# Swin block in raw Bass: residual loads released from the projection adds, and the front layernorm (statistics, centring, roots, scaling) moved earlier in each batch

A Trainium2 kernel in raw Bass, reviewed for correctness before it was run.

## The reference

~~~python
import numpy as np
import jax
import jax.numpy as jnp
def _softmax(x, axis=-1):
    return jax.nn.softmax(x, axis=axis)
def _gelu(x):
    return jax.nn.gelu(x, approximate=True)
def _silu(x):
    return jax.nn.silu(x)
def _sigmoid(x):
    return jax.nn.sigmoid(x)
def _layernorm(x, axis=-1, eps=1e-05):
    m = jnp.mean(x, axis=axis, keepdims=True)
    v = jnp.var(x, axis=axis, keepdims=True)
    return (x - m) / jnp.sqrt(v + eps)
def _scatter_add(tgt, idx, src, axis=0):
    return tgt.at[idx].add(src)
def _segment_sum(src, seg, n):
    return jax.ops.segment_sum(src, seg, n)
kernel_name = 'mk_conv_seq_d1_conv_nhwc96_r2_b53883'
def setup_inputs(seed: int=0):
    np.random.seed(seed)
    _w = jnp.asarray
    def _rec_inputs():
        import jax
        import jax.numpy as jnp
        _gk = jax.random.key(seed)
        x = -0.0002221 + 1 * jax.random.normal(jax.random.fold_in(_gk, 1), (4, 128, 128, 48), jnp.float32)
        return x
    x = _rec_inputs()
    def _L0_conv_setup():
        import jax, jax.numpy as jnp
        import numpy as np
        B, H, W, C = (4, 128, 128, 48)
        WIN = 8
        HEADS = 3
        HD = C // HEADS
        SCALE = HD ** (-0.5)
        N = WIN * WIN
        HID = 4 * C
        def _rel_pos_index(w):
            coords = np.stack(np.meshgrid(np.arange(w), np.arange(w), indexing='ij')).reshape(2, -1)
            rel = coords[:, :, None] - coords[:, None, :]
            rel = rel.transpose(1, 2, 0).astype(np.int64)
            rel[:, :, 0] += w - 1
            rel[:, :, 1] += w - 1
            rel[:, :, 0] *= 2 * w - 1
            return jnp.asarray(rel.sum(-1))
        REL_IDX = _rel_pos_index(WIN)
        def layernorm(x, g, b, eps=1e-05):
            mu = jnp.mean(x, -1, keepdims=True)
            var = jnp.mean(jnp.square(x - mu), -1, keepdims=True)
            return (x - mu) * jax.lax.rsqrt(var + eps) * g + b
        key = jax.random.key(seed)
        ks = jax.random.split(key, 8)
        s = 0.02
        return {'x': jax.random.normal(ks[0], (B, H, W, C), jnp.float32), 'norm1_g': jnp.ones((C,), jnp.float32), 'norm1_b': jnp.zeros((C,), jnp.float32), 'qkv_w': jax.random.normal(ks[1], (C, 3 * C), jnp.float32) * s, 'qkv_b': jnp.zeros((3 * C,), jnp.float32), 'proj_w': jax.random.normal(ks[2], (C, C), jnp.float32) * s, 'proj_b': jnp.zeros((C,), jnp.float32), 'rel_bias_table': jax.random.normal(ks[3], ((2 * WIN - 1) ** 2, HEADS), jnp.float32) * s, 'norm2_g': jnp.ones((C,), jnp.float32), 'norm2_b': jnp.zeros((C,), jnp.float32), 'fc1_w': jax.random.normal(ks[4], (C, HID), jnp.float32) * s, 'fc1_b': jnp.zeros((HID,), jnp.float32), 'fc2_w': jax.random.normal(ks[5], (HID, C), jnp.float32) * s, 'fc2_b': jnp.zeros((C,), jnp.float32)}
    _L0_conv_all = _L0_conv_setup()
    _L0_conv_in = {k: v for k, v in _L0_conv_all.items() if k in ('norm1_g', 'norm1_b', 'qkv_w', 'qkv_b', 'proj_w', 'proj_b', 'rel_bias_table', 'norm2_g', 'norm2_b', 'fc1_w', 'fc1_b', 'fc2_w', 'fc2_b')}
    del _L0_conv_all
    return {'x': x, 'L0_conv_norm1_g': _L0_conv_in['norm1_g'], 'L0_conv_norm1_b': _L0_conv_in['norm1_b'], 'L0_conv_qkv_w': _L0_conv_in['qkv_w'], 'L0_conv_qkv_b': _L0_conv_in['qkv_b'], 'L0_conv_proj_w': _L0_conv_in['proj_w'], 'L0_conv_proj_b': _L0_conv_in['proj_b'], 'L0_conv_rel_bias_table': _L0_conv_in['rel_bias_table'], 'L0_conv_norm2_g': _L0_conv_in['norm2_g'], 'L0_conv_norm2_b': _L0_conv_in['norm2_b'], 'L0_conv_fc1_w': _L0_conv_in['fc1_w'], 'L0_conv_fc1_b': _L0_conv_in['fc1_b'], 'L0_conv_fc2_w': _L0_conv_in['fc2_w'], 'L0_conv_fc2_b': _L0_conv_in['fc2_b']}
def reference(x, L0_conv_norm1_g, L0_conv_norm1_b, L0_conv_qkv_w, L0_conv_qkv_b, L0_conv_proj_w, L0_conv_proj_b, L0_conv_rel_bias_table, L0_conv_norm2_g, L0_conv_norm2_b, L0_conv_fc1_w, L0_conv_fc1_b, L0_conv_fc2_w, L0_conv_fc2_b):
    import jax
    import jax.numpy as jnp
    def _L0_conv_ref(x, norm1_g, norm1_b, qkv_w, qkv_b, proj_w, proj_b, rel_bias_table, norm2_g, norm2_b, fc1_w, fc1_b, fc2_w, fc2_b):
        import jax, jax.numpy as jnp
        import numpy as np
        B, H, W, C = (4, 128, 128, 48)
        WIN = 8
        HEADS = 3
        HD = C // HEADS
        SCALE = HD ** (-0.5)
        N = WIN * WIN
        HID = 4 * C
        def _rel_pos_index(w):
            coords = np.stack(np.meshgrid(np.arange(w), np.arange(w), indexing='ij')).reshape(2, -1)
            rel = coords[:, :, None] - coords[:, None, :]
            rel = rel.transpose(1, 2, 0).astype(np.int64)
            rel[:, :, 0] += w - 1
            rel[:, :, 1] += w - 1
            rel[:, :, 0] *= 2 * w - 1
            return jnp.asarray(rel.sum(-1))
        REL_IDX = _rel_pos_index(WIN)
        def layernorm(x, g, b, eps=1e-05):
            mu = jnp.mean(x, -1, keepdims=True)
            var = jnp.mean(jnp.square(x - mu), -1, keepdims=True)
            return (x - mu) * jax.lax.rsqrt(var + eps) * g + b
        shortcut = x
        h = layernorm(x, norm1_g, norm1_b)
        hw = h.reshape(B, H // WIN, WIN, W // WIN, WIN, C)
        hw = hw.transpose(0, 1, 3, 2, 4, 5).reshape(-1, N, C)
        Bw = hw.shape[0]
        qkv = hw @ qkv_w + qkv_b
        qkv = qkv.reshape(Bw, N, 3, HEADS, HD)
        q = jnp.transpose(qkv[:, :, 0], (0, 2, 1, 3))
        k = jnp.transpose(qkv[:, :, 1], (0, 2, 1, 3))
        v = jnp.transpose(qkv[:, :, 2], (0, 2, 1, 3))
        attn = jnp.einsum('bhnd,bhmd->bhnm', q * SCALE, k)
        bias = rel_bias_table[REL_IDX].transpose(2, 0, 1)
        attn = jax.nn.softmax(attn + bias[None], axis=-1)
        out = jnp.einsum('bhnm,bhmd->bhnd', attn, v)
        out = out.transpose(0, 2, 1, 3).reshape(Bw, N, C)
        out = out @ proj_w + proj_b
        out = out.reshape(B, H // WIN, W // WIN, WIN, WIN, C)
        out = out.transpose(0, 1, 3, 2, 4, 5).reshape(B, H, W, C)
        x = shortcut + out
        h2 = layernorm(x, norm2_g, norm2_b)
        mlp = jax.nn.gelu(h2 @ fc1_w + fc1_b, approximate=False) @ fc2_w + fc2_b
        return x + mlp
    def _gn(v, G=32, eps=1e-05):
        B_, H_, W_, C_ = v.shape
        g = v.reshape(B_, H_, W_, G, C_ // G)
        m = jnp.mean(g, axis=(1, 2, 4), keepdims=True)
        s = jnp.var(g, axis=(1, 2, 4), keepdims=True)
        return ((g - m) / jnp.sqrt(s + eps)).reshape(v.shape)
    def _ln_c(v, eps=1e-06):
        m = jnp.mean(v, axis=-1, keepdims=True)
        s = jnp.var(v, axis=-1, keepdims=True)
        return (v - m) / jnp.sqrt(s + eps)
    def _ln_t(v, eps=1e-05):
        m = jnp.mean(v, axis=-1, keepdims=True)
        s = jnp.var(v, axis=-1, keepdims=True)
        return (v - m) / jnp.sqrt(s + eps)
    def _to_tokens(v):
        B_, H_, W_, C_ = v.shape
        return v.reshape(B_, H_ * W_, C_)
    def _from_tokens(t, like):
        return t.reshape(like.shape)
    x = _L0_conv_ref(x, L0_conv_norm1_g, L0_conv_norm1_b, L0_conv_qkv_w, L0_conv_qkv_b, L0_conv_proj_w, L0_conv_proj_b, L0_conv_rel_bias_table, L0_conv_norm2_g, L0_conv_norm2_b, L0_conv_fc1_w, L0_conv_fc1_b, L0_conv_fc2_w, L0_conv_fc2_b)
    return x
_drawn_inputs = setup_inputs
def setup_inputs(seed=0):
    import zlib
    import numpy as np
    out = dict(_drawn_inputs(seed))
    spreads = {'L0_conv_norm1_g': (1.0, 0.6),
     'L0_conv_norm1_b': (0.0, 0.8),
     'L0_conv_qkv_b': (0.0, 0.715),
     'L0_conv_proj_b': (0.0, 0.1),
     'L0_conv_norm2_g': (1.0, 0.6),
     'L0_conv_norm2_b': (0.0, 0.8),
     'L0_conv_fc1_b': (0.0, 0.447),
     'L0_conv_fc2_b': (0.0, 0.1)}
    factors = {'L0_conv_qkv_w': 8.0,
     'L0_conv_proj_w': 5.56,
     'L0_conv_rel_bias_table': 8.0,
     'L0_conv_fc1_w': 2.78}
    for name, (base, spread) in spreads.items():
        noise = np.random.default_rng([zlib.crc32(name.encode()), seed]).standard_normal(out[name].shape)
        drawn = base * np.exp(spread * noise) if base else spread * noise
        out[name] = jnp.asarray(drawn.astype(out[name].dtype))
    for name, factor in factors.items():
        out[name] = (out[name] * factor).astype(out[name].dtype)
    return out
~~~

## The kernel before

This version passed the check below.

Parts that the change does not touch are left out, as marked.

~~~python
from contextlib import ExitStack
import numpy as np
import concourse.bass as bass
from concourse import mybir
from concourse.alu_op_type import AluOpType as ALU
F32 = mybir.dt.float32
F32R = mybir.dt.float32r
ACT = mybir.ActivationFunctionType
AX = mybir.AxisListType
IMAGES, H, W, C = 4, 128, 128, 48
WIN = 8
TOK = WIN * WIN
HEADS = 3
HD = C // HEADS
HID = 4 * C
SCALE = HD ** -0.5
EPS = 1e-5
STRIPES = IMAGES * H // WIN
BATCHES = STRIPES // 2
QUADS = 8
HALF = 4
C2 = 2 * C
ROW = 2 * WIN * C
REL = 2 * WIN - 1
TABLE = REL * REL
CHUNKS = 2 * HID // 128
MIX = 2 * 2 * HD + 2
UNITS = 4
GROUPS = 2 * WIN
PAD = 64
def swin_block(nc, x, n1g, n1b, qkvw, qkvb, projw, projb, table, n2g, n2b, w1, b1, w2, b2, out):
    with ExitStack() as ctx:
        def sb(name, shape, dtype=F32):
            return ctx.enter_context(nc.sbuf_tensor(name, shape, dtype))
        def ps(name):
            return ctx.enter_context(nc.psum_tensor(name, [128, 512], F32))
        def sem(name):
            return ctx.enter_context(nc.semaphore(name))
# ... lines 39 to 138 left out
        proj_mm = sem("proj_mm")
        x2_ok = sem("x2_ok")
        stats2_ok = sem("stats2_ok")
        normed2_ok = sem("normed2_ok")
# ... lines 143 to 153 left out
        QKV_DMAS, TABLE_DMAS, WEIGHT_DMAS = 6, WIN, 21
        SMALL_STEPS = 10
        FRONT_STEPS = 14
        def wait(eng, semaphore, count):
            if not (isinstance(count, int) and count <= 0):
                eng.wait_ge(semaphore, count)
        def batches(eng, body):
# ... lines 161 to 164 left out
        def front_batches(eng, body):
            body(0, True, False, True)
            with eng.Fori(1, BATCHES - 2) as n:
                body(n, False, False, True)
            body(BATCHES - 2, False, False, False)
            body(BATCHES - 1, False, True, False)
        def x2_batch(n):
            return x2[:, bass.ds(n * ROW, ROW)].rearrange("p (a j c) -> p a j c", a=2, j=WIN)
        def x2_half(n, half):
            return x2_batch(n)[:, :, HALF * half:HALF * half + HALF, :].rearrange("p a j c -> p j a c")
        def broadcast(ap, axis, count):
            shape = list(ap.shape)
            shape.insert(axis, count)
            return ap.unsqueeze(axis).to_broadcast(shape)
        def token_view(tokens, half):
            view = tokens.rearrange("c k (ai j) -> c j (k ai)", j=WIN)
            return view[:, HALF * half:HALF * half + HALF, :]
        block = ctx.enter_context(nc.Block())
        @block.sync
        def _(sp):
            def load_front(n):
                for k in range(QUADS):
                    sp.dma_start(x_in[2 * WIN * k:2 * WIN * k + 2 * WIN, :],
                                 x_front[2 * n + k // HALF, k % HALF]).then_inc(x_loaded, 16)
            for k in range(HALF):
                sp.dma_start(x_in[2 * WIN * k:2 * WIN * k + 2 * WIN, :], x_front[0, k]).then_inc(x_loaded, 16)
            sp.wait_ge(zeroed, 1)
            counts = {qkv_in: 0, table_in: 0, weights_in: 0}
            def load(dst, src, done):
                sp.dma_start(dst, src).then_inc(done, 16)
                counts[done] += 1
            def row(v):
                return v.rearrange("(o n) -> o n", o=1)
            def column(v):
                return v.rearrange("(n o) -> n o", o=1)
            def load_twice(dst, src, done):
                for b in range(2):
                    load(dst[C * b:C * b + C, :], src, done)
            load_twice(wqkv_in[:, :], qkvw, qkv_in)
            load_twice(gains[:, 0:1], column(n1g), qkv_in)
            load(shifts[0:C, C2:C2 + 1], column(n1b), qkv_in)
            load(bias_row[C2:C2 + 1, 0:3 * C], row(qkvb), qkv_in)
            for pi in range(WIN):
                load(pos_in[WIN * pi:WIN * pi + WIN, :, :], bass.AP(
                    table.tensor, REL * pi, [[1, WIN], [TABLE, HEADS], [1, REL * (WIN - 1) + WIN]]), table_in)
            for k in range(QUADS):
                sp.dma_start(x_second[2 * WIN * k:2 * WIN * k + 2 * WIN, :],
                             x_front[2 + k // HALF, k % HALF]).then_inc(second_loaded, 16)
            for a in range(2):
                at = PAD * a
                load(wfc1_in[at:at + C, :], w1, weights_in)
                load(wfc1_in[at + C:at + C + 1, :], row(b1), weights_in)
                load(fc1_gain[at:at + C, :], column(n2g), weights_in)
                load(fc1_shift[:, at + C:at + C + 1], column(n2b), weights_in)
            for h in range(HEADS):
                for a in range(2):
                    at = HD * (2 * h + a)
                    load(wproj[at:at + HD, C * a:C * a + C], projw[HD * h:HD * h + HD, :], weights_in)
            for b in range(2):
                load(wproj[C2:C2 + 1, C * b:C * b + C], row(projb), weights_in)
                at = HID * b
                while at < HID * (b + 1):
                    end = min(HID * (b + 1), (at // 128 + 1) * 128)
                    load(wfc2[at % 128:at % 128 + end - at, at // 128, C * b:C * b + C],
                         w2[at - HID * b:end - HID * b, :], weights_in)
                    at = end
            load(fc2_bias[:, :], row(b2).to_broadcast([128, C]), weights_in)
            assert tuple(counts.values()) == (QKV_DMAS, TABLE_DMAS, WEIGHT_DMAS), counts
            def body(n, more):
                if more:
                    sp.wait_ge(small_step, 10 if isinstance(n, int) else FRONT_STEPS * (n + 1) + 10)
                    load_front(n + 2)
                wait(sp, x2_ok, 2 * n)
                for s in range(2):
                    for a in range(2):
                        sp.dma_start(x2[64 * s:64 * s + 64, bass.ds(n * ROW + a * (ROW // 2), ROW // 2)],
                                     x_back[2 * n + s, a]).then_inc(res_loaded, 16)
            body(0, True)
            with sp.Fori(1, BATCHES - 2) as n:
                body(n, True)
            body(BATCHES - 2, False)
            body(BATCHES - 1, False)
            with sp.Fori(0, BATCHES) as n:
                sp.wait_ge(out_ok, 2 * n + 2)
                for s in range(2):
                    for a in range(2):
                        sp.dma_start(out_back[2 * n + s, a],
                                     x2[64 * s:64 * s + 64, bass.ds(n * ROW + a * (ROW // 2), ROW // 2)]
                                     ).then_inc(stored, 16)
            sp.wait_ge(stored, 64 * BATCHES)
        def norm_sums(pool, done, step):
            mean_even, mean_odd, sq_even, sq_odd = (stats[:, :, f] for f in (1, 4, 2, 5))
            total, gap, squares, gap2, mean, scaled, quarter, variance = (small[:, f, :] for f in range(8))
            pool.tensor_tensor(total, mean_even, mean_odd, ALU.add).then_inc(step, 1)
            pool.tensor_tensor(gap, mean_even, mean_odd, ALU.subtract).then_inc(step, 1)
            pool.tensor_tensor(squares, sq_even, sq_odd, ALU.add).then_inc(step, 1)
            pool.wait_ge(step, done + 3)
            pool.tensor_tensor(gap2, gap, gap, ALU.mult).then_inc(step, 1)
            pool.tensor_scalar(mean, total, 0.5, None, ALU.mult).then_inc(step, 1)
            pool.tensor_scalar(scaled, squares, 1.0 / C, EPS, ALU.mult, ALU.add).then_inc(step, 1)
            pool.wait_ge(step, done + 6)
            pool.tensor_tensor(quarter, gap2, fourth[:, :], ALU.mult).then_inc(step, 1)
            pool.wait_ge(step, done + 7)
            pool.tensor_tensor(variance, scaled, quarter, ALU.add).then_inc(step, 1)
        def centre(pool, source, groups, step):
            pool.tensor_tensor(centred[:, groups, :], source[:, groups, :], broadcast(small[:, 4, groups], 2, C),
                               ALU.subtract).then_inc(step, 1)
        def root(pool, groups, step):
            pool.tensor_tensor(rstd[:, groups], small[:, 7, groups], minus_half[:, groups], ALU.pow).then_inc(step, 1)
        def scale_half(pool, half, target):
            js = slice(HALF * half, HALF * half + HALF)
            return pool.tensor_tensor(
                target[:, :, js, :],
                centred[:, :, :].rearrange("p (w j) c -> p w j c", w=2)[:, :, js, :],
                broadcast(rstd[:, :].rearrange("p (w j) -> p w j", w=2)[:, :, js], 3, C), ALU.mult)
        @block.gpsimd
        def _(pool):
            pool.memset(wfc2[:, :, :], 0.0)
            pool.memset(wproj[0:C2, :], 0.0)
            pool.memset(wfc1_in[:, :], 0.0)
            pool.memset(fc1_gain[:, :], 1.0)
            pool.memset(fc1_shift[:, :], 0.0)
            pool.memset(shifts[:, :], 0.0).then_inc(zeroed, 1)
            pool.memset(ident[:, :], 0.0)
            pool.memset(flip[:, :, :], 0.0)
            pool.memset(minus_half[:, :], -0.5)
            pool.memset(fourth[:, :], 0.25)
            pool.memset(window_mask[:, :], 1.0)
            pool.memset(row_mask[:, :, :], SCALE).then_inc(pool_step, 1)
            pool.wait_ge(pool_step, 1)
            pool.affine_select(out=ident[:, :], in_=ident[:, :], compare_op=ALU.not_equal, fill=1.0,
                               base=0, pattern=[[-1, 128]], channel_multiplier=1)
            pool.affine_select(out=flip[:, :, :], in_=flip[:, :, :], compare_op=ALU.not_equal, fill=1.0,
                               base=1 - TOK, pattern=[[0, 2], [1, TOK]], channel_multiplier=1)
            pool.affine_select(out=window_mask[:, :], in_=window_mask[:, :], compare_op=ALU.is_ge, fill=0.0,
                               base=0, pattern=[[-C, 2]], channel_multiplier=1)
            pool.affine_select(out=row_mask[:, :, :], in_=row_mask[:, :, :], compare_op=ALU.is_ge, fill=0.0,
                               base=0, pattern=[[-2 * HD, HEADS], [-HD, 2]], channel_multiplier=1).then_inc(pool_step, 1)
            pool.wait_ge(pool_step, 2)
            pool.affine_select(out=window_mask[:, :], in_=window_mask[:, :], compare_op=ALU.is_ge, fill=0.0,
                               base=C - 1, pattern=[[C, 2]], channel_multiplier=-1)
            pool.affine_select(out=row_mask[:, :, :], in_=row_mask[:, :, :], compare_op=ALU.is_ge, fill=0.0,
                               base=HD - 1, pattern=[[2 * HD, HEADS], [HD, 2]], channel_multiplier=-1
                               ).then_inc(consts_made, 1)
            x_groups = x_in[:, :].rearrange("p (g c) -> p g c", c=C)
            def front_sums(n):
                pool.wait_ge(stats_ok, n + 1)
                norm_sums(pool, FRONT_STEPS * n, small_step)
            def front_centre(n, source=x_groups):
                for w in range(2):
                    centre(pool, source, slice(WIN * w, WIN * w + WIN), small_step)
                pool.wait_ge(small_step, FRONT_STEPS * n + 8)
            def front_root(half, w):
                at = WIN * w + HALF * half
                root(pool, slice(at, at + HALF), small_step)
            def front_scale(n, half):
                pool.wait_ge(small_step, FRONT_STEPS * n + 12 + 2 * half)
                wait(pool, turned, 2 * n - 1 + half)
                scale_half(pool, half, normed[:, :, :].rearrange("p j (w c) -> p w j c", w=2)).then_inc(normed_ok, 1)
            def back_groups(n):
                return x2_batch(n).rearrange("p a j c -> p (a j) c")
            def back_sums(n):
                pool.wait_ge(stats2_ok, n + 1)
                norm_sums(pool, SMALL_STEPS * n, small2_step)
            def back_centre(n):
                centre(pool, back_groups(n), slice(0, GROUPS), small2_step)
                pool.wait_ge(small2_step, SMALL_STEPS * n + 8)
            def back_root(n):
                root(pool, slice(0, GROUPS), small2_step)
                pool.wait_ge(small2_step, SMALL_STEPS * n + 10)
            def back_scale(n, half):
                wait(pool, turned2, 2 * n - 1 + half)
                target = normed2[:, :, :, 0:C].rearrange("p j w c -> p w j c")
                scale_half(pool, half, target).then_inc(normed2_ok, 1)
            def lower(g, k):
                wait(pool, max_ok, g + 1)
                wait(pool, probs_ok, g - 1)
                pool.tensor_tensor(lowered[:, k % 2, :, :], biased[:, k % 2, :, :],
                                   broadcast(row_top[:, k % 2, :], 2, TOK), ALU.subtract).then_inc(lowered_ok, 1)
            front_sums(0)
            front_centre(0)
            for half in range(2):
                front_root(half, 0)
                front_root(half, 1)
                front_scale(0, half)
            front_sums(1)
            front_centre(1, x_second[:, :].rearrange("p (g c) -> p g c", c=C))
            def body(n, first, last, more):
                for k in range(QUADS):
                    lower(QUADS * n + k, k)
                    if k == 0 and not last:
                        front_root(0, 0)
                        front_root(0, 1)
                    if k == 1 and not last:
                        front_root(1, 0)
                        front_root(1, 1)
                    if k == 2 and not last:
                        front_scale(n + 1, 0)
                        front_scale(n + 1, 1)
                    if k == 6 and more:
                        front_sums(n + 2)
                    if k == 7 and more:
                        front_centre(n + 2)
                    if last and k == 2:
                        back_sums(0)
                        back_centre(0)
                    if last and k == 3:
                        back_root(0)
                    if last and k in (4, 5):
                        back_scale(0, k - 4)
            front_batches(pool, body)
            def norm_back(n):
                back_sums(n)
                back_centre(n)
                back_root(n)
                for half in range(2):
                    back_scale(n, half)
            with pool.Fori(1, BATCHES) as n:
                norm_back(n)
        @block.tensor
        def _(pe):
            def turn_tokens(half):
                for m in range(HALF):
                    mm = pe.transpose(x_ps[half][0:C2, 128 * m:128 * m + 128], normed[:, HALF * half + m, :], ident[:, :])
                mm.then_inc(turned, 1)
            def group_tokens(part):
                return tokens_t[:, UNITS * part:UNITS * part + UNITS, :].rearrange("p k t -> p (k t)")
            def project_q(bank, part):
                pe.matmul(bank[0:C2, :], wqkv[:, 0:C2], group_tokens(part), start=True, stop=True).then_inc(q_mm, 1)
            def project_k(bank, part):
                pe.matmul(bank[0:C2, :], wqkv[:, C2:2 * C2], group_tokens(part), start=True, stop=True).then_inc(k_mm, 1)
            def project_v(bank, part):
                for u in range(UNITS):
                    mm = pe.matmul(bank[:, C2 * u:C2 * u + C2], tokens_t[:, UNITS * part + u, :], wqkv[:, 2 * C2:3 * C2],
                                   start=True, stop=True)
                mm.then_inc(v_mm, 1)
            def scores(k):
                part, u = divmod(k, UNITS)
                for a in range(2):
                    at = HEADS * TOK * a
                    mm = pe.matmul(scores_ps[k % 2][:, at:at + HEADS * TOK],
                                   q_blocks[:, part, u, a, :, :].rearrange("p b q -> p (b q)"),
                                   k_blocks[:, part, u, a, :, :].rearrange("p h t -> p (h t)"), start=True, stop=True)
                mm.then_inc(scores_mm, 1)
            def turn_probs(k):
                for h in range(HEADS):
                    mm = pe.transpose(probs_t_ps[:, 128 * h:128 * h + 128],
                                      probs[:, k % 2, h, :, :].rearrange("p a t -> p (a t)"), ident[:, :])
                mm.then_inc(probs_turned, 1)
            def mix(k):
                part, u = divmod(k % QUADS, UNITS)
                for h in range(HEADS):
                    at = MIX * (HEADS * (k % 2) + h)
                    mm = pe.matmul(mixed_ps[:, at:at + MIX], probs_t[:, h, :], v_blocks[:, part, u, h, :],
                                   start=True, stop=True)
                mm.then_inc(mixed_mm, 1)
            def turn_heads(bank, part):
                for u in range(UNITS):
                    mm = pe.transpose(bank[0:C2, 128 * u:128 * u + 128], heads[:, part, u, :], ident[:, :])
                mm.then_inc(heads_turned, 1)
            def project_heads(bank, half):
                for m in range(HALF):
                    mm = pe.matmul(bank[:, C2 * m:C2 * m + C2], heads_t[:, HALF * half + m, :], wproj[:, :],
                                   start=True, stop=True)
                mm.then_inc(proj_mm, 1)
            def turn_tokens2(half):
                for m in range(HALF):
                    mm = pe.transpose(turn2_ps[:, 128 * m:128 * m + 128],
                                      normed2[:, HALF * half + m, :, :].rearrange("p w c -> p (w c)"), ident[:, :])
                mm.then_inc(turned2, 1)
            def fc1_chunk(r, half, chunk):
                wait(pe, hidden_ok, CHUNKS * (r - 1) + chunk + 1)
                bank = fc1_ps[chunk][:, :]
                pe.matmul(bank, wfc1_low[:, 128 * chunk:128 * chunk + 128], tokens2_high[:, half, :],
                          start=True, stop=False)
# ... lines 440 to 445 left out
            def fc2(half):
# ... lines 447 to 451 left out
                mm.then_inc(fc2_mm, 1)
            def fill(n, k, first, last):
                if k == 0:
                    wait(pe, x2_ok, 2 * n - 2)
                    project_q(x_ps[0], 1)
                    if not first:
                        wait(pe, heads_ok, 4 * n - 2)
                        turn_heads(x_ps[1], 0)
# ... lines 460 to 464 left out
                if k == 3:
                    if not first:
                        wait(pe, k_ok, 2 * n + 2)
                        wait(pe, heads_ok, 4 * n)
                        turn_heads(x_ps[2], 1)
                    if not last:
                        wait(pe, q_ok, 2 * n + 2)
                        wait(pe, normed_ok, 2 * n + 3)
# ... lines 473 to 485 left out
                if k == 5:
                    if last:
                        wait(pe, normed2_ok, 1)
                        turn_tokens2(0)
                    else:
# ... lines 491 to 493 left out
                        project_k(x_ps[2], 0)
                if k == 6 and not first:
                    project_heads(x_ps[0], 1)
                if k == 7:
                    if last:
                        wait(pe, tokens2_t_ok, 1)
                        wait(pe, tokens2_block_ok, 1)
                        fc1_chunk(0, 0, 0)
                        wait(pe, x2_ok, 2 * n)
                        fc1_chunk(0, 0, 1)
                        fc1_chunk(0, 0, 2)
                        wait(pe, normed2_ok, 2)
                        turn_tokens2(1)
                    else:
                        if first:
                            wait(pe, weights_ok, 1)
                        wait(pe, x2_ok, 2 * n - 1)
                        project_v(x_ps[3], 0)
            def turn_probs_of(u, k):
                wait(pe, probs_ok, u + 1)
                wait(pe, probs_t_ok, u)
                turn_probs(k)
            def body(n, first, last):
                s0 = QUADS * n
                for k in range(QUADS):
# ... lines 519 to 522 left out
                    scores(k)
                    if not (first and k < 2):
                        turn_probs_of(s0 + k - 2, k)
                    fill(n, k, first, last)
                    if not (first and k < 2):
                        wait(pe, probs_t_ok, s0 + k - 1)
                        if k % 2 == 0:
# ... lines 530 to 561 left out
            def fc1(r, half):
                for chunk in range(CHUNKS):
                    fc1_chunk(r, half, chunk)
            def back(n, first, last):
                for half in range(2):
                    r = 2 * n + half
                    if first and half == 0:
                        continue
                    wait(pe, tokens2_t_ok, r + 1)
                    wait(pe, tokens2_block_ok, r + 1)
                    if first:
# ... lines 573 to 575 left out
                        turn_heads(scores_ps[1], 1)
                    if not (last and half == 1):
                        wait(pe, normed2_ok, r + 2)
                        turn_tokens2(1 - half)
                    if not first:
                        fc1(r, half)
                    wait(pe, hidden_ok, CHUNKS * r)
# ... lines 583 to 593 left out
        def _(act):
# ... lines 595 to 624 left out
            def heads_out(bank, part):
                at = 2 * WIN * UNITS * part
                act.activation(heads_t[0:C2, :, at:at + 2 * WIN * UNITS],
                               bank[0:C2, :].rearrange("c (ubi j) -> c j ubi", j=WIN), ACT.Copy).then_inc(heads_t_ok, 1)
            def body(n, first, last):
                s0 = QUADS * n
                for k in range(QUADS):
                    if not (first and k < 2):
                        wait(act, probs_turned, s0 + k - 1)
                        probs_t_out()
                    if not (first and k == 0):
                        exp_of(s0 + k - 1, (k - 1) % QUADS)
                    if k == 0:
                        wait(act, v_mm, 2 * n + 1)
                        v_out(0)
                    if k == 1 and not first:
                        wait(act, heads_turned, 2 * n - 1)
                        heads_out(x_ps[1], 0)
# ... lines 643 to 645 left out
                    if k == 3:
                        wait(act, v_mm, 2 * n + 2)
                        v_out(1)
                        if not first:
                            wait(act, heads_turned, 2 * n)
                            heads_out(x_ps[2], 1)
                    if k == 4 and not last:
                        for half in range(2):
                            wait(act, turned, 2 * n + 3 + half)
                            tokens_out(half)
                    if k == 6:
                        if last:
                            wait(act, turned2, 1)
                            tokens2_out(0)
# ... lines 660 to 683 left out
            probs_t_out()
            def back(n, first, last):
                for half in range(2):
                    r = 2 * n + half
                    if first and half == 1:
                        act.wait_ge(heads_turned, 2 * BATCHES)
                        heads_out(scores_ps[1], 1)
                    if not (first and half == 0) and not (last and half == 1):
                        wait(act, turned2, r + 2)
                        tokens2_out(1 - half)
# ... lines 694 to 699 left out
        def _(dve):
# ... lines 701 to 753 left out
                dve.wait_ge(setup_dve, 5)
                for a in range(2):
                    rows = slice(PAD * a, PAD * a + PAD)
                    dve.tensor_tensor(wfc1_low[rows, HID * a:HID * a + HID], wfc1[rows, :],
                                      wfc1_high[rows, :].bitcast(F32), ALU.subtract)
                    source = slice(0, 64) if a else slice(128, HID)
                    ins = dve.tensor_copy(wfc1_shared[:, a, 64 * a:64 * a + 64], wfc1_high[:, source].bitcast(F32))
                ins.then_inc(weights_ok, 1)
            def q_out(bank, part):
                dve.tensor_tensor(
                    q_blocks[:, part, :, :, :, :].rearrange("p u a b q -> p (u a) b q"),
                    broadcast(bank[0:C2, :].rearrange("p (ua q) -> p ua q", q=TOK), 2, 2),
                    broadcast(broadcast(q_mask[:, :], 1, 2 * UNITS), 3, TOK), ALU.mult).then_inc(q_ok, 1)
            def top(g, k):
                rows = scores_ps[k % 2][:, 0:2 * HEADS * TOK]
                wait(dve, lowered_ok, g - 1)
                dve.tensor_tensor(biased[:, k % 2, :, :].rearrange("p (a h) t -> p a (h t)", a=2),
                                  rows.rearrange("p (a n) -> p a n", a=2), broadcast(pos[:, :], 1, 2), ALU.add
                                  ).then_inc(biased_ok, 1)
                dve.wait_ge(biased_ok, g + 1)
                dve.tensor_reduce(row_top[:, k % 2, :], biased[:, k % 2, :, :], AX.X, ALU.max).then_inc(max_ok, 1)
            def normalise(pair, part, at):
                mixed = mixed_ps[:, 0:2 * HEADS * MIX].rearrange("p (uh m) -> p uh m", m=MIX)
                dve.reciprocal(inv_sum[:, :, :], mixed[:, :, MIX - 2:MIX]).then_inc(inv_ok, 1)
                dve.wait_ge(inv_ok, pair + 1)
                for b in range(2):
                    rows = slice(TOK * b, TOK * b + TOK)
                    own = mixed[rows, :, 2 * HD * b:2 * HD * b + 2 * HD].rearrange("p uh (a d) -> p uh a d", a=2)
                    ins = dve.tensor_tensor(
                        heads[rows, part, at:at + 2, :].rearrange("p u (h a d) -> p (u h) a d", h=HEADS, a=2), own,
                        broadcast(inv_sum[rows, :, :], 3, HD), ALU.mult)
                ins.then_inc(heads_ok, 1)
            def tokens2_rest(r, half):
                for a in range(2):
                    own, other = slice(PAD * a, PAD * a + PAD), slice(PAD * (1 - a), PAD * (2 - a))
                    wait(dve, tokens2_high_ok, 2 * r + a + 1)
                    ins = dve.tensor_tensor(tokens2_both[other, half, a, :], turn2_ps[own, :],
                                            tokens2_both[own, half, a, :].bitcast(F32), ALU.subtract)
                ins.then_inc(tokens2_t_ok, 1)
            def add_proj(n, bank, half):
                tokens = x2_half(n, half)
                dve.wait_ge(proj_mm, 2 * n + half + 1)
                dve.tensor_tensor(tokens, bank[:, 0:HALF * C2].rearrange("p (j a c) -> p j a c", j=HALF, a=2),
                                  tokens, ALU.add).then_inc(x2_ok, 1)
            def stats_front(n, part):
                if part == 0:
                    wait(dve, small_step, FRONT_STEPS * (n - 1) + 3)
                    wait(dve, x_loaded, 16 * QUADS * n)
                ins = take_stats(x_groups, range(WIN * part, WIN * part + WIN))
                if part == 1:
                    ins.then_inc(stats_ok, 1)
            def body(n, first, last, more):
                s0 = QUADS * n
                for k in range(QUADS):
                    if k % 2 == 0 and not (first and k < 4):
                        if k % UNITS == 0:
                            wait(dve, heads_turned, 2 * n - 2 + k // UNITS)
                        wait(dve, mixed_mm, s0 + k - 2)
                        normalise(4 * n + k // 2 - 2, 1 - k // UNITS, k % UNITS)
                    wait(dve, scores_mm, s0 + k + 1)
                    top(s0 + k, k)
                    if k == 1:
                        wait(dve, q_mm, 2 * n + 2)
                        q_out(x_ps[0], 1)
                    if last and k in (1, 4):
                        if k == 1:
                            dve.wait_ge(small_step, FRONT_STEPS * (BATCHES - 1) + 3)
                        else:
                            dve.wait_ge(small2_step, 3)
                        dve.wait_ge(x2_ok, 2 * (k // 4) + 2)
                        stats_back(k // 4, 0)
                        stats_back(k // 4, 1).then_inc(stats2_ok, 1)
                    if more and k in (4, 5):
                        stats_front(n + 2, k - 4)
                    if k == 5 and not first:
                        dve.wait_ge(res_loaded, 64 * n)
                        add_proj(n - 1, x_ps[3], 0)
                    if k == 5 and first:
                        other_weights()
                    if k == 6:
                        if last:
                            tokens2_rest(0, 0)
                        else:
                            wait(dve, q_mm, 2 * n + 3)
                            q_out(x_ps[1], 0)
                    if k == 7 and not first:
                        add_proj(n - 1, x_ps[0], 1)
            dve.wait_ge(small_step, 3)
            dve.wait_ge(second_loaded, 16 * QUADS)
            take_stats(x_second[:, :].rearrange("p (g c) -> p g c", c=C), range(GROUPS)).then_inc(stats_ok, 1)
            dve.wait_ge(pos_mm, 1)
            dve.tensor_copy(pos[:, :], probs_t_ps[:, 0:HEADS * TOK]).then_inc(pos_ready, 1)
            dve.wait_ge(q_mm, 1)
            q_out(x_ps[1], 0)
            dve.wait_ge(pos_ready, 1)
            front_batches(dve, body)
            total = QUADS * BATCHES
            dve.wait_ge(heads_turned, 2 * BATCHES - 2)
            dve.wait_ge(mixed_mm, total - 2)
            normalise(total // 2 - 2, 1, 0)
            tokens2_rest(1, 1)
            dve.wait_ge(mixed_mm, total)
            normalise(total // 2 - 1, 1, 2)
            dve.wait_ge(small2_step, SMALL_STEPS + 3)
            stats_back(2, 0)
            stats_back(2, 1).then_inc(stats2_ok, 1)
            def add_mlp(n, half):
                tokens = x2_half(n, half)
                dve.tensor_tensor(tokens, fc2_ps[half][:, 0:HALF * C2].rearrange("p (j a c) -> p j a c", j=HALF, a=2),
                                  tokens, ALU.add).then_inc(out_ok, 1)
            def back(n, first, last, more):
                for half in range(2):
                    r = 2 * n + half
                    if not (first and half == 0) and not (last and half == 1):
                        tokens2_rest(r + 1, 1 - half)
                    if half == 0 and more and not first:
                        wait(dve, small2_step, SMALL_STEPS * (n + 1) + 3)
                        stats_back(n + 2, 0)
                        stats_back(n + 2, 1).then_inc(stats2_ok, 1)
                    if half == 1:
                        wait(dve, normed2_ok, 2 * n + 2)
                        residual = x2_batch(n).rearrange("p a j c -> p (a j) c")
                        dve.tensor_tensor(residual, residual, broadcast(fc2_bias[:, :], 1, GROUPS),
                                          ALU.add).then_inc(biased2_ok, 1)
                    if not (first and half == 0):
                        if half == 1:
                            wait(dve, biased2_ok, n + 1)
                        wait(dve, fc2_mm, r)
                        add_mlp(n if half else n - 1, 1 - half)
            back(0, True, False, True)
            dve.wait_ge(res_loaded, 64 * BATCHES)
            add_proj(BATCHES - 1, mixed_ps, 0)
            add_proj(BATCHES - 1, probs_t_ps, 1)
            dve.wait_ge(x2_ok, 2 * BATCHES)
            with dve.Fori(1, BATCHES - 2) as n:
                back(n, False, False, True)
            back(BATCHES - 2, False, False, False)
            back(BATCHES - 1, False, True, False)
            dve.wait_ge(fc2_mm, 2 * BATCHES)
            add_mlp(BATCHES - 1, 1)
_P = "L0_conv_"
_INS = ["x"] + [_P + n for n in ("norm1_g", "norm1_b", "qkv_w", "qkv_b", "proj_w", "proj_b", "rel_bias_table",
                                 "norm2_g", "norm2_b", "fc1_w", "fc1_b", "fc2_w", "fc2_b")]
def kernel(**inputs):
    import concourse.bacc as bacc
    from concourse.bass_utils import run_bass_kernel_spmd
    nc = bacc.Bacc("TRN2", target_bir_lowering=False, num_devices=1)
    arrays, args = {}, []
    for name in _INS:
# ... lines 903 to 907 left out
        args.append(nc.dram_tensor(f"in_{name}", a.shape, mybir.dt.from_np(a.dtype), kind="ExternalInput").ap())
    args.append(nc.dram_tensor("out", (IMAGES, H, W, C), F32, kind="ExternalOutput").ap())
# ... lines 910 to 913 left out
~~~

## The change

The change shortens the front-layernorm path that feeds the next batch. The Vector engine takes statistics one unit earlier, GpSimd runs sums and centring one unit earlier, and the first-half roots move to the end of the previous batch so that both `front_scale` calls can run at k == 1. The sync engine no longer holds residual loads until the previous batch's projection has been added. Each batch owns its own `ROW` columns of `x2`, so those loads and the following `load_front` can be issued as soon as the input buffer is free.

~~~diff
--- before.py
+++ after.py
@@ -233,9 +233,8 @@
             def body(n, more):
                 if more:
                     sp.wait_ge(small_step, 10 if isinstance(n, int) else FRONT_STEPS * (n + 1) + 10)
                     load_front(n + 2)
-                wait(sp, x2_ok, 2 * n)
                 for s in range(2):
                     for a in range(2):
                         sp.dma_start(x2[64 * s:64 * s + 64, bass.ds(n * ROW + a * (ROW // 2), ROW // 2)],
                                      x_back[2 * n + s, a]).then_inc(res_loaded, 16)
@@ -348,24 +347,26 @@
                 front_root(half, 1)
                 front_scale(0, half)
             front_sums(1)
             front_centre(1, x_second[:, :].rearrange("p (g c) -> p g c", c=C))
+            front_root(0, 0)
+            front_root(0, 1)
             def body(n, first, last, more):
                 for k in range(QUADS):
                     lower(QUADS * n + k, k)
                     if k == 0 and not last:
+                        front_root(1, 0)
+                        front_root(1, 1)
+                    if k == 1 and not last:
+                        front_scale(n + 1, 0)
+                        front_scale(n + 1, 1)
+                    if k == 5 and more:
+                        front_sums(n + 2)
+                    if k == 6 and more:
+                        front_centre(n + 2)
+                    if k == 7 and more:
                         front_root(0, 0)
                         front_root(0, 1)
-                    if k == 1 and not last:
-                        front_root(1, 0)
-                        front_root(1, 1)
-                    if k == 2 and not last:
-                        front_scale(n + 1, 0)
-                        front_scale(n + 1, 1)
-                    if k == 6 and more:
-                        front_sums(n + 2)
-                    if k == 7 and more:
-                        front_centre(n + 2)
                     if last and k == 2:
                         back_sums(0)
                         back_centre(0)
                     if last and k == 3:
@@ -822,10 +823,10 @@
                             dve.wait_ge(small2_step, 3)
                         dve.wait_ge(x2_ok, 2 * (k // 4) + 2)
                         stats_back(k // 4, 0)
                         stats_back(k // 4, 1).then_inc(stats2_ok, 1)
-                    if more and k in (4, 5):
-                        stats_front(n + 2, k - 4)
+                    if more and k in (3, 4):
+                        stats_front(n + 2, k - 3)
                     if k == 5 and not first:
                         dve.wait_ge(res_loaded, 64 * n)
                         add_proj(n - 1, x_ps[3], 0)
                     if k == 5 and first:
~~~

## The check

The check is the build for the chip, then a run in the instruction-level simulator with its race detector on. The run must end, and the outputs must be finite and agree with the reference within bounds. The ways it can end:

A. it passes
B. a data race: two accesses to the same memory (SBUF, PSUM or DRAM) that nothing orders, a PSUM bank conflict among them
C. a semaphore race: a wait that different increments can meet, or an increment or clear that is not ordered with a wait and can change what the wait sees
D. deadlock or hang: instructions wait on each other for ever, whether the build finds the cycle, the simulator stops, or the run times out
E. NaN or inf turns up in an output or on the way
F. wrong values: finite, but they differ from the reference by more than the check allows
G. a read of memory that was never written or still holds another tile's data, or an access out of bounds
H. the build refuses the kernel: no space, an operand or instruction that the hardware rules do not allow, or a check of the builder such as low-precision accumulation
I. the chip stops the program with an error

## The review, before the run

**`res_loaded` (least trusted).** Each sync `body(n)` issues four residual DMAs, each with `.then_inc(res_loaded, 16)`, so a batch adds 64. The Vector engine runs `dve.wait_ge(res_loaded, 64 * n)` at k == 5 of body n, then `add_proj(n - 1, x_ps[3], 0)`. The wait is meant to say that batches 0..n-1 have landed.

Before the change, `wait(sp, x2_ok, 2 * n)` stood in front of batch n's loads. `x2_ok` reaches 2n only after `add_proj(n-1, ..., 1)`, which follows the Vector engine's wait for 64·n. So no increment of batch n could exist until that wait had passed, and only one set of increments could meet it.

With the line gone, batch n's loads are gated only by `small_step >= FRONT_STEPS * (n + 1) + 10`.
- For n = 1 that is 38, the centring of front batch 2, which GpSimd now does at k == 6 of body 0.
- The Vector engine waits for `res_loaded >= 64` at k == 5 of body 1.
- Nothing orders batch 0's four loads, whose 64 increments the wait means, before batch 1's four, and nothing orders batch 1's increments after the wait. Up to 128 increments can be posted, and a mix of the two batches can make 64.

The tail is worse. `body(BATCHES - 2, False)` and `body(BATCHES - 1, False)` now contain no wait. Batches 29, 30 and 31 go out back to back: twelve DMAs and 192 increments on one semaphore, against separate waits for 64·30, 64·31 and 64·32.

Sharing one issuing queue does not rescue this. The Trainium skill's page "DMA: Bandwidth & Descriptors" says a DMA's 16 increments come from engines that finish independently, so a later transfer's early increments can fill the count for an earlier one. It asks for one semaphore per in-flight slot.

In practice the old data has probably landed long before, so values would likely be right. A race detector judges the ordering, however. The other visible DMA semaphores keep the discipline: `second_loaded` is separate from `x_loaded`, setup has three semaphores, and `stored` is awaited only at its total.

**`x2` data.** Slots are disjoint (`n * ROW`), so early loads overwrite no other batch. The removed wait protected the semaphore's meaning, not the bytes.

**`x_loaded` / `x_in`.** Safe. `load_front(n + 2)` still waits until the last batch in `x_in` is centred. `stats_front(n+2)` waits for 128·(n+2), and only one refill is in flight.

**`small_step` counts.** Safe. Each front batch still does 8 sums, 2 centrings and 4 roots, 14 in all, in the same order. `front_scale` waits for +12 and +14, both issued by k == 0. Body 29 makes the first-half roots of batch 31, body 30 finishes them, and body 31 does none.

**`stats`.** Safe. `stats_front(n+2)` at k == 3 waits for 14(n+1)+3, produced at k == 5 of GpSimd body n-1 or in the prelude. `front_sums(n+2)` at k == 5 needs `stats_ok` n+3, given after k == 4.

**`small`, `centred`, `rstd`.** Reuse is on one engine. `front_scale(n+1)` reads at k == 1, and rewrites come at k == 5, 6 and 7, and at k == 0 of the next body. By then `lower`'s `max_ok` wait implies, through the tensor engine, that `normed_ok` was seen.

**`normed`.** The `turned` wait of 2n+1+half refers to transposes of batch n, done in tensor body n-1, so k == 1 cannot deadlock.

**Deadlock.** The sync engine loses a wait and gains none. The moved steps depend on earlier units only.

**PSUM, shapes, dtypes, numerics.** Untouched.

Chances: A 14%, B 7%, C 74%, D 2%, E 0.5%, F 1%, G 1%, H 0.5%, I 0%.

Forecast: C.

## The result

The version failed with a semaphore race.

~~~text
SemaphoreRace: DVE (I-2465) waits for semaphore $116 res_loaded >= 64, which can be met by SP (I-109) (incremented it to 16), SP (I-110) (incremented it to 32), SP (I-111) (incremented it to 48), SP (I-112) (incremented it to 64) and also by SP (I-183) (incremented it to 80), SP (I-194) (incremented it to 96), SP (I-207) (incremented it to 112), SP (I-218) (incremented it to 128): on hardware the wait may pass after either.
~~~

## The repair

A later version passed the same check. Against the failing version:

~~~diff
--- before.py
+++ after.py
@@ -228,18 +228,19 @@
                     load(wfc2[at % 128:at % 128 + end - at, at // 128, C * b:C * b + C],
                          w2[at - HID * b:end - HID * b, :], weights_in)
                     at = end
             load(fc2_bias[:, :], row(b2).to_broadcast([128, C]), weights_in)
             assert tuple(counts.values()) == (QKV_DMAS, TABLE_DMAS, WEIGHT_DMAS), counts
             def body(n, more):
                 if more:
                     sp.wait_ge(small_step, 10 if isinstance(n, int) else FRONT_STEPS * (n + 1) + 10)
                     load_front(n + 2)
+                wait(sp, x2_ok, 2 * n - 1)
                 for s in range(2):
                     for a in range(2):
                         sp.dma_start(x2[64 * s:64 * s + 64, bass.ds(n * ROW + a * (ROW // 2), ROW // 2)],
                                      x_back[2 * n + s, a]).then_inc(res_loaded, 16)
             body(0, True)
             with sp.Fori(1, BATCHES - 2) as n:
                 body(n, True)
             body(BATCHES - 2, False)
             body(BATCHES - 1, False)
~~~

## Why

**The fault.** The change deleted one line from the sync engine's `body`: `wait(sp, x2_ok, 2 * n)`. That line stood between batch n's residual loads and everything before them. Each batch issues four loads with `.then_inc(res_loaded, 16)`, so batches 0 to n-1 bring `res_loaded` to 64·n. The Vector engine relies on this with `dve.wait_ge(res_loaded, 64 * n)` at k == 5, just before `add_proj(n - 1, x_ps[3], 0)`.

**The message, counted out.** A wait for 64 is the wait with n = 1, in the Vector engine's second batch.
- The increments to 16, 32, 48 and 64 are the first four on the semaphore. They are batch 0's loads, from `body(0, True)`.
- The increments to 80, 96, 112 and 128 are the fifth to eighth. They are batch 1's loads, from the first trip of the sync loop.

Without the deleted line, batch 1's loads wait only for `small_step >= FRONT_STEPS * (n + 1) + 10`, which is 14·2 + 10 = 38. GpSimd reaches 38 when it centres front batch 2, at k == 6 of its body 0. Nothing in that chain needs the Vector engine to have passed its wait at k == 5 of body 1. Nothing makes the sync engine wait for batch 0's data before it issues batch 1's either.

Up to 128 can therefore be posted while the wait asks for 64, and a mix of both batches can meet it. The tool says exactly this: the wait "may pass after either".

The same gap exists on later trips. It is widest at the end, where `body(BATCHES - 2, False)` and `body(BATCHES - 1, False)` hold no wait at all. The tool names only the wait for 64.

**Before the change.** `x2_ok` rises by one for each `add_proj`. It reaches 2n after the second `add_proj` of batch n-1, which follows the wait for 64·n on the same engine. No increment of batch n could exist before that wait had passed.

**The repair.** The one added line is `wait(sp, x2_ok, 2 * n - 1)`. The value 2n-1 is given by `add_proj(n - 1, x_ps[3], 0)`, the first `x2_ok` increment after the wait for 64·n. Batch n's loads are thus issued only after that wait has been met by batches 0 to n-1 alone.

For n = 0 the count is -1 and the `wait` helper emits nothing, which is right, since no earlier batch exists. The last two bodies get waits for 59 and 61. The final `dve.wait_ge(res_loaded, 64 * BATCHES)` needs every increment, so it has only one way to be met.

This cures the fault, because the mixed count can no longer arise. It also releases the loads at k == 5, where the original line released them at k == 7.

**What has nothing to do with it.** The moved `front_root`, `front_scale`, `front_sums`, `front_centre` and `stats_front` calls all stay in the version that passed. The bytes of `x2` were not in dispute either, since each batch owns its own `ROW` columns.

**Not settled.** Deleting the wait without the other moves was not run. By the code it would race too: centring at k == 7 of body 0 does not depend on the Vector engine's wait in body 1 having passed either. The checker stopped at one wait, so the failing version's output values are not shown.

## On a chip

It could do harm: the Trainium skill's page "DMA: Bandwidth & Descriptors" states that when two DMAs in flight share a semaphore, early completions of the later one can satisfy a wait meant for the earlier, and reports stale partitions from this on trn2. Here `add_proj` would then read residual columns of `x2` that had not landed, and the late load could overwrite its result. How often this would happen is not shown; batch 0 is issued long before batch 1, so the early trips look unlikely to hit it; the last three batches can be in flight together, but by the printed gates the waits that need them come more than a batch later.

## The review in hindsight

The forecast was right, and the review named the exact wait and the two sets of increments that the tool later printed. The deciding step was to ask what the deleted line had protected: "The removed wait protected the semaphore's meaning, not the bytes." Disjoint `ROW` slices of `x2` make the line look redundant, and the review checked the counter separately from the data.

It also did the arithmetic for one trip (38 on `small_step`, 64 on `res_loaded`, up to 128 posted) and refused to let the shared issuing queue count as ordering. Its remark that values would likely be right was kept apart from what a race detector judges, so it did not drift to A or F.

The passing repair, which adds one wait and leaves every moved step in place, agrees with the review's finding that those steps were safe. No real flaw shows.

## What to carry to other kernels

When a wait in front of a DMA is removed because the destination is free, check also what the wait did for the DMA's completion semaphore. If a consumer waits for 64·n on a running count, check what keeps the increments of batch n from helping to meet that wait, such as an order after the wait or a separate semaphore for each in-flight batch. One issuing queue does not give that order. Here the feedback wait could be loosened to the first event that follows the consumer's wait, 2n-1 in place of 2n; in another kernel, check also what else such a wait orders.
